# A change to a kernel

A Trainium2 kernel in raw Bass. Each change is traced through the code before it is run; then its result is given, and at the end why.

## The inputs

The reference program's inputs, by name, type and shape:

~~~text
L0_attn_hidden_states: float32 [4, 512, 128]
L0_attn_Wq: float32 [128, 128]
L0_attn_bq: float32 [128]
L0_attn_Wk: float32 [128, 128]
L0_attn_bk: float32 [128]
L0_attn_Wv: float32 [128, 128]
L0_attn_bv: float32 [128]
L0_attn_Wo: float32 [128, 128]
L0_attn_bo: float32 [128]
L0_attn_Weq: float32 [128, 128]
L0_attn_beq: float32 [128]
L0_attn_Wek: float32 [128, 128]
L0_attn_bek: float32 [128]
L0_attn_amp_w: float32 [16, 128]
L0_attn_amp_b: float32 [16]
L0_attn_ph_w: float32 [16, 128]
L0_attn_ph_b: float32 [16]
L0_attn_mix_w: float32 [16, 8, 8]
L0_attn_mix_b: float32 [16, 8]
L0_attn_ln_g: float32 [128]
L0_attn_ln_b: float32 [128]
L0_ffn_kernel: bfloat16 [128, 128]
L0_ffn_input_scale: float32 [1]
L0_ffn_kernel_scale: float32 [1]
L0_ffn_bias: bfloat16 [128]
~~~

## The kernel

This version passes the check below.

~~~python
import concourse.bass as bass
from concourse import mybir
from contextlib import ExitStack
import math
fp32 = mybir.dt.float32
bf16 = mybir.dt.bfloat16
u32 = mybir.dt.uint32
ALU = mybir.AluOpType
ACT = mybir.ActivationFunctionType
B, S, D, H = 4, 512, 128, 16
HD = D // H
P = 128
NT = S // P
GH = 4
NG = H // GH
CH = 8
R = 2 * HD
TERMS = 6
KR = TERMS * R
MP = 3
SUP, DECAY, ENT, EPS = 0.3, 0.1, 0.5, 1e-5
SCALE = 1.0 / math.sqrt(HD)
NEG = -3.0e38
GROUPS = ((0, 3), (3 * R, 2), (5 * R, 1))
def attention_block(nc, hs, hsT, wqk, bqk, fac_q, fac_k, wv, wv_nat, mixbd, bv_col, mixb, wap, bap,
                    bv_row, wo, bo, ln_g, ln_b, kern, s_in, s_k, fbias, ident, diagfix, kmask,
                    scratch, out):
    ctx = ExitStack()
    with ctx:
        def sb(name, shape, dt=fp32):
            return ctx.enter_context(nc.sbuf_tensor(name, shape, dt))
        def pb(name):
            return ctx.enter_context(nc.psum_tensor(name, [P, 512], fp32))
        def sem(name):
            return ctx.enter_context(nc.semaphore(name))
        hsT_sb = sb("hsT_sb", [P, B * S])
        hs_sb = sb("hs_sb", [P, B * NT, D])
        wqk_sb = sb("wqk_sb", [P, 4, P])
        bqk_sb = sb("bqk_sb", [P, 4])
        fac_sb = [sb("facq_sb", [P, 2, S]), sb("fack_sb", [P, 2, S])]
        bvc_sb = sb("bvc_sb", [P, 1])
        wap_sb = sb("wap_sb", [P, 2 * H])
        bap_sb = sb("bap_sb", [P, 2 * H])
        wo_sb = sb("wo_sb", [P, D])
        bo_sb = sb("bo_sb", [P, D])
        g_sb = sb("g_sb", [P, D])
        b_sb = sb("b_sb", [P, D])
        kern_sb = sb("kern_sb", [P, D], bf16)
        kq_sb = sb("kq_sb", [P, D], bf16)
        sc_sb = sb("sc_sb", [P, 2])
        rs_sb = sb("rs_sb", [P, 2])
        ss_sb = sb("ss_sb", [P, 1])
        fb_sb = sb("fb_sb", [P, D], bf16)
        id_sb = sb("id_sb", [P, P])
        idb_sb = sb("idb_sb", [P, P], bf16)
        fix_sb = sb("fix_sb", [P, P])
        km_sb = sb("km_sb", [P, 2])
        neghalf = sb("neghalf", [P, NT])
        halfpi = sb("halfpi", [P, 1])
        proj = sb("proj", [P, S])
        faced = sb("faced", [P, 2, S])
        parts = sb("parts", [P, 3, 2, S], bf16)
        Qst = sb("Qst", [P, NG, 2, GH, S], bf16)
        Kst = sb("Kst", [P, NG, 2, GH, S], bf16)
        Kd = sb("Kd", [P, 2, 2, S], bf16)
        fixed_all = sb("fixed", [P, NT * (S + P)])
        R_all = sb("R_sb", [P, 2, NT * (S + P)])
        Rm = sb("Rm", [P, 2, GH, NT, P])
        mx = sb("mx", [P, 2, GH * NT])
        mneg = sb("mneg", [P, GH * NT])
        mparts = sb("mparts", [P, P], bf16)
        mrows = sb("mrows", [MP * GH * NT, P], bf16)
        PT = sb("PT", [P, 2, GH, S])
        V = sb("V", [P, B * NT, H, HD])
        Vst = sb("Vst", [P, 2, NT, GH, 32])
        CT = sb("CT", [P, NG, S])
        by_tile = lambda x: x[:, 0:NT * S].rearrange("p (t n) -> p t n", t=NT)
        on_diagonal = lambda x: x[:, :].rearrange("p (t n) -> p t n", t=NT)[:, :, 0:P]
        fixed, fixed_diag = by_tile(fixed_all), on_diagonal(fixed_all)
        scored = [by_tile(R_all[:, i, :]) for i in range(2)]
        scored_diag = [on_diagonal(R_all[:, i, :]) for i in range(2)]
        mpart = lambda i: mparts[:, i * GH * NT:(i + 1) * GH * NT]
        early = PT[:, :, :, :].rearrange("p a b c -> p (a b c)")
        at = [0]
        def lent(n):
            at[0] += n
            return early[:, at[0] - n:at[0]]
        wv_sb = lent(2 * D)
        wvn_sb, mix_sb, bvb_sb = lent(D), lent(D), lent(P)
        bvv_sb = lent(2 * D)
        ap_sb = lent(B * NT * 2 * H).rearrange("p (i n) -> p i n", n=2 * H)
        co_sb = lent(4 * B * NT * H).rearrange("p (k n) -> p k n", k=4)
        VS = Rm[:, :, :, :, :].rearrange("p a b c d -> p (a b c d)").rearrange("p (i n) -> p i n", n=2 * D)
        rden = sb("rden", [P, NT, H])
        x1 = sb("x1", [P, NT, D])
        x2 = sb("x2", [P, NT, D])
        st = sb("st", [P, NT, 6])
        mv = sb("mv", [P, NT, 2])
        ve = sb("ve", [P, NT])
        rstd = sb("rstd", [P, NT])
        q1 = sb("q1", [P, NT, D])
        q2 = sb("q2", [P, NT, D])
        cn = q1
        cnT = q2[:, :, :].rearrange("p t n -> p (t n)")
        xb = sb("xb", [P, NT, D], bf16)
        xq = sb("xq", [P, NT, D], bf16)
        xqT = sb("xqT", [P, S], bf16)
        SB = [pb(f"SB{i}") for i in range(3)]
        EB = pb("EB")
        ST = [pb("ST0"), pb("ST1")]
        CB = pb("CB")
        MB = pb("MB")
        VP = [CB, SB[2]]
        MBh = MB[:, :].bitcast(bf16)
        in_first = sem("in_first")
        in_rest = sem("in_rest")
        const_set = sem("const_set")
        proj_ready = sem("proj_ready")
        proj_copied = sem("proj_copied")
        faced_ready = sem("faced_ready")
        hi_ready = sem("hi_ready")
        left_ready = sem("left_ready")
        mid_ready = sem("mid_ready")
        parts_ready = sem("parts_ready")
        parts_stored = sem("parts_stored")
        stacks_in = [sem(f"stacks_in{i}") for i in range(NG)]
        kd_ready = sem("kd_ready")
        e_ready = sem("e_ready")
        fixed_ready = sem("fixed_ready")
        s_ready = sem("s_ready")
        r_ready = sem("r_ready")
        rm_ready = sem("rm_ready")
        msplit = sem("msplit")
        mt_ready = sem("mt_ready")
        mt_copied = sem("mt_copied")
        mrows_in = sem("mrows_in")
        st_ready = sem("st_ready")
        exp_ready = sem("exp_ready")
        v_ready = sem("v_ready")
        pv_ready = sem("pv_ready")
        ct_copied = sem("ct_copied")
        vp_ready = sem("vp_ready")
        vp_copied = sem("vp_copied")
        vprep = sem("vprep")
        vact = sem("vact")
        v_mixed = sem("v_mixed")
        c_pe = sem("c_pe")
        c_dve = sem("c_dve")
        c_pool = sem("c_pool")
        c_act = sem("c_act")
        k_dve = sem("k_dve")
        out_done = sem("out_done")
        passed = sem("passed")
        PE_C, DVE_C, POOL_C, ACT_C = 8, 59, 9, 2
        CONTEXT_AT = [(3, 0), (3, 2), (5, 1), (5, 3)]
        NORMED_AT, OUTPUT_AT, QUANTIZED_AT, FFN_AT = (6, 2), (7, 1), (13, 1), (14, 1)
        def hold(eng, s, value):
            if isinstance(value, int):
                if value > 0:
                    eng.wait_ge(s, value)
            else:
                eng.wait_ge(s, value)
        def hold_apart(eng, s, value):
            hold(eng, s, value)
            if not isinstance(value, int):
                eng.sem_inc(passed, 1)
        block = ctx.enter_context(nc.Block())
        NFIRST, NREST = 6, 19
        @block.sync
        def _(sp):
            def take(s, dst, src):
                sp.dma_start(dst, src).then_inc(s, 16)
            sp.sem_inc(out_done, 16)
            take(in_first, wqk_sb[:, :, :], wqk)
            take(in_first, hsT_sb[:, :], hsT)
            take(in_first, bqk_sb[:, :], bqk)
            take(in_first, fac_sb[0][:, :, :], fac_q)
            take(in_first, fac_sb[1][:, :, :], fac_k)
            take(in_first, id_sb[:, :], ident)
            take(in_rest, wap_sb[:, :], wap)
            take(in_rest, wvn_sb[:, :], wv_nat)
            take(in_rest, mix_sb[:, :], mixbd)
            take(in_rest, wv_sb[:, 0:D], wv)
            take(in_rest, bvc_sb[:, :], bv_col)
            take(in_rest, bap_sb[:, :], bap.partition_broadcast(P))
            take(in_rest, bvv_sb[:, 0:D], bv_row.partition_broadcast(P))
            take(in_rest, bvv_sb[:, D:2 * D], mixb.partition_broadcast(P))
            take(in_rest, fix_sb[:, :], diagfix)
            take(in_rest, km_sb[:, :], kmask)
            take(in_rest, hs_sb[:, :, :], hs.rearrange("(i p) d -> p i d", p=P))
            take(in_rest, wo_sb[:, :], wo)
            take(in_rest, bo_sb[:, :], bo.partition_broadcast(P))
            take(in_rest, g_sb[:, :], ln_g.partition_broadcast(P))
            take(in_rest, b_sb[:, :], ln_b.partition_broadcast(P))
            take(in_rest, kern_sb[:, :], kern)
            take(in_rest, fb_sb[:, :], fbias.partition_broadcast(P))
            take(in_rest, sc_sb[:, 0:1], s_in.partition_broadcast(P))
            take(in_rest, sc_sb[:, 1:2], s_k.partition_broadcast(P))
            def store_parts(b, k):
                hold_apart(sp, parts_ready, 4 * b + (k + 1))
                dst = scratch[b, k % 2, k // 2].rearrange("p f r h n -> (r h) (p f) n")
                sp.dma_start(dst, parts[:, :, :, :].rearrange("p a f n -> p (a f) n")).then_inc(parts_stored, 16)
            def load_stacks(b, c):
                bb, g = (b, c) if c < NG else (b + 1, c - NG)
                hold_apart(sp, st_ready, 64 * b + 16 * (c - 3))
                hold_apart(sp, parts_stored, 64 * bb + (32 * (g // 2) + 32))
                for side, st_ in ((0, Qst), (1, Kst)):
                    for f in range(2):
                        src = scratch[bb, side, g // 2, :, f, :, 4 * (g % 2):4 * (g % 2) + 4, :]\
                            .rearrange("p r h n -> r p (h n)")
                        for row, n in GROUPS:
                            part = 3 - n
                            if side == 0:
                                from_ = src[:, part:part + 1, :].broadcast_to([R, n, GH * S])
                            else:
                                from_ = src[:, 0:n, :]
                            sp.dma_start(st_[row:row + n * R, g, f, :, :].rearrange("p j n -> p (j n)"), from_)\
                                .then_inc(stacks_in[g], 16)
            for k in range(4):
                store_parts(0, k)
                if k == 1:
                    load_stacks(0, 0)
                    load_stacks(0, 1)
            load_stacks(0, 2)
            def write_out(b):
                hold_apart(sp, c_dve, DVE_C * b + DVE_C)
                sp.dma_start(out[b].rearrange("(t p) d -> p t d", p=P), x1[:, :, :]).then_inc(out_done, 16)
            def body(b, first=False, last=False):
                for c in range(NG):
                    if not last:
                        store_parts(b + 1, c)
                    if not last or c == 0:
                        load_stacks(b, c + 3)
                if not first:
                    write_out(b - 1)
            body(0, first=True)
            with sp.Fori(1, B - 1) as b:
                body(b)
            body(B - 1, last=True)
            write_out(B - 1)
            sp.wait_ge(out_done, 16 * B + 16)
        @block.tensor
        def _(pe):
            mm = nc.tensor.matmul
            def project(b, k, wait_sem, wait_value):
                hold(pe, wait_sem, wait_value)
                mm(MB[:, :], wqk_sb[:, k, :], hsT_sb[:, bass.ds(b * S, S)] if not isinstance(b, int)
                   else hsT_sb[:, b * S:b * S + S], start=True, stop=True).then_inc(proj_ready, 1)
            def entangled(b, c, j):
                g = c % NG
                if j == 0:
                    hold(pe, stacks_in[g], (12 * 16) * b + (12 * 16) * (1 + c // NG))
                hold(pe, kd_ready, 32 * b + (8 * c + 2 * j + 2))
                hold(pe, fixed_ready, 16 * b + (4 * c + j))
                for t in range(NT):
                    tile = slice(t * P, t * P + P)
                    e = mm(EB[:, tile], Qst[0:KR, g, 0, j, tile], Kd[0:KR, j % 2, 1, tile], start=True, stop=True)
                e.then_inc(e_ready, 1)
            def scores(b, c, j, t):
                g = c % NG
                tile = slice(t * P, t * P + P)
                i = 4 * j + t
                hold(pe, r_ready, 64 * b + (16 * c + (i - 2 if i else 0)))
                bank = SB[i % 3]
                s = mm(bank[:, tile], Qst[0:KR, g, 0, j, tile], Kd[0:KR, j % 2, 0, tile], start=True, stop=True)
                if t > 0:
                    s = mm(bank[:, 0:t * P], Qst[0:KR, g, 0, j, tile], Kst[0:KR, g, 0, j, 0:t * P],
                           start=True, stop=True)
                if t < NT - 1:
                    s = mm(bank[:, (t + 1) * P:S], Qst[0:KR, g, 1, j, tile],
                           Kst[0:KR, g, 1, j, (t + 1) * P:S], start=True, stop=True)
                s.then_inc(s_ready, 1)
            KM = KR + MP
            def scores_t(b, c, t, j):
                g = c % NG
                if t == 0 and j == 0:
                    hold(pe, mrows_in, 128 * b + 32 * (c + 1))
                    hold(pe, rm_ready, 16 * b + 4 * (c + 1))
                tile = slice(t * P, t * P + P)
                hold(pe, exp_ready, 64 * b + (16 * c + 4 * t + j - 1))
                bank = ST[j % 2]
                s = mm(bank[:, tile], Rm[:, c % 2, j, t, :], id_sb[:, :], start=True, stop=True, is_transpose=True)
                if t < NT - 1:
                    s = mm(bank[:, (t + 1) * P:S], Kst[0:KM, g, 0, j, tile], Qst[0:KM, g, 0, j, (t + 1) * P:S],
                           start=True, stop=True)
                if t > 0:
                    s = mm(bank[:, 0:t * P], Kst[0:KM, g, 1, j, tile], Qst[0:KM, g, 1, j, 0:t * P],
                           start=True, stop=True)
                s.then_inc(st_ready, 1)
            def contexts(b, c, t):
                if t == 0:
                    hold(pe, v_ready, 4 * b + (c + 1))
                    hold(pe, ct_copied, 4 * b + c)
                hold(pe, exp_ready, 64 * b + (16 * c + 4 * t + 4))
                for j in range(GH):
                    m = mm(CB[32 * j:32 * j + 32, :], Vst[:, c % 2, t, j, :], PT[:, t % 2, j, :],
                           start=(t == 0), stop=(t == NT - 1))
                m.then_inc(pv_ready, 1)
            def maxima_t(b, c, first):
                hold(pe, msplit, 16 * b + 4 * (c + 1))
                if first and c == 0:
                    hold(pe, proj_copied, 4)
                if not first and c in (1, 2):
                    hold(pe, c_dve, DVE_C * (b - 1) + (4, 9)[c - 1])
                mm(MBh[:, 0:P], mparts[:, :], idb_sb[:, :],
                   start=True, stop=True, is_transpose=True).then_inc(mt_ready, 1)
            def ending(b, slot, i):
                n = lambda x: PE_C * b + x
                after_dve = lambda x: hold(pe, c_dve, DVE_C * b + x)
                if (slot, i) in CONTEXT_AT:
                    t = CONTEXT_AT.index((slot, i))
                    if t == 0:
                        hold(pe, ct_copied, 4 * b + 4)
                    if t > 0:
                        after_dve(2 * t)
                    for g in range(NG):
                        m = mm(MB[:, g * P:g * P + P], CT[:, g, t * P:t * P + P], id_sb[:, :],
                               start=True, stop=True, is_transpose=True)
                    m.then_inc(c_pe, 1)
                if (slot, i) == NORMED_AT:
                    after_dve(8)
                    for t in range(NT):
                        m = mm(MB[:, t * P:t * P + P], cn[:, t, :], id_sb[:, :], start=True, stop=True, is_transpose=True)
                    m.then_inc(c_pe, 1)
                if (slot, i) == OUTPUT_AT:
                    hold(pe, c_act, ACT_C * b + 1)
                    for t in range(NT):
                        m = mm(MB[:, t * P:t * P + P], cnT[:, t * P:t * P + P], wo_sb[:, :], start=True, stop=True)
                    m.then_inc(c_pe, 1)
                if (slot, i) == QUANTIZED_AT:
                    after_dve(44)
                    for t in range(NT):
                        m = mm(MBh[:, t * P:t * P + P], xq[:, t, :], idb_sb[:, :], start=True, stop=True, is_transpose=True)
                    m.then_inc(c_pe, 1)
                if (slot, i) == (15, 3):
                    after_dve(45)
                if (slot, i) == FFN_AT:
                    hold(pe, c_act, ACT_C * b + 2)
                    for t in range(NT):
                        m = mm(MB[:, t * P:t * P + P], xqT[:, t * P:t * P + P], kq_sb[:, :], start=True, stop=True)
                    m.then_inc(c_pe, 1)
            pe.wait_ge(in_rest, 16 * NREST)
            mm(ST[0][:, 0:D], wvn_sb[:, :], mix_sb[:, :], start=True, stop=True)
            pe.wait_ge(vprep, 1)
            mm(ST[0][:, D:2 * D], bvb_sb[:, :], mix_sb[:, :], start=True, stop=True).then_inc(vp_ready, 1)
            pe.wait_ge(in_first, 16 * NFIRST)
            for k in range(4):
                project(0, k, proj_copied, k)
            for i in range(B * NT):
                m = mm(ST[1][:, i * 2 * H:(i + 1) * 2 * H], hsT_sb[:, i * P:i * P + P], wap_sb[:, :],
                       start=True, stop=True)
            m.then_inc(vp_ready, 1)
            pe.wait_ge(vprep, 3)
            for i in range(B * NT // 2):
                hold(pe, vp_copied, i - 1)
                for h_ in range(2):
                    m = mm(VP[i % 2][:, h_ * 2 * D:(h_ + 1) * 2 * D],
                           hsT_sb[:, (2 * i + h_) * P:(2 * i + h_ + 1) * P], wv_sb[:, :], start=True, stop=True)
                m.then_inc(vp_ready, 1)
            entangled(0, 0, 0)
            for j in range(GH):
                for t in range(NT):
                    scores(0, 0, j, t)
                    if j == 0 and t == 1:
                        hold(pe, vp_copied, B * NT // 2)
                    if t == 3:
                        entangled(0, (j + 1) // GH, (j + 1) % GH)
            pe.wait_ge(vprep, 4)
            def step(b, c, t, first, last):
                for i in range(NT):
                    if not (last and c == NG - 1):
                        scores(b, c + 1, t, i)
                    n_ = 4 * (c + 1) + t + 1
                    if i == 3 and not (last and n_ >= H):
                        entangled(b, n_ // 4, n_ % 4)
                    if not (first and c == 0 and t == 0):
                        scores_t(b, c - (t < 1), (t - 1) % NT, i)
                    if i == 1 and not (first and c == 0 and t < 2):
                        contexts(b, c - (t < 2), (t - 2) % NT)
                    if i == 1 and t == 0:
                        maxima_t(b, c, first)
                    if i == 2 and t == 0 and not last:
                        project(b + 1, c, mt_copied, 4 * b + (c + 1))
                    if i == 0 and t == 1 and not last:
                        hold(pe, proj_copied, 4 * b + (c + 5))
                    if not first:
                        ending(b - 1, 4 * c + t, i)
            def body(b, first=False, last=False):
                for c in range(NG):
                    for t in range(NT):
                        step(b, c, t, first, last)
            body(0, first=True)
            with pe.Fori(1, B - 1) as b:
                body(b)
            body(B - 1, last=True)
            for j in range(GH):
                scores_t(B - 1, NG - 1, NT - 1, j)
            contexts(B - 1, NG - 1, NT - 2)
            contexts(B - 1, NG - 1, NT - 1)
            for slot in range(16):
                for i in range(4):
                    ending(B - 1, slot, i)
        @block.scalar
        def _(act):
            def copy_proj(b, k):
                hold(act, proj_ready, 4 * b + (k + 1))
                hold(act, faced_ready, 4 * b + k)
                nc.scalar.activation(proj[:, :], MB[:, :], ACT.Identity, bias=bqk_sb[:, k:k + 1])\
                    .then_inc(proj_copied, 1)
            def cast_hi(b, k):
                hold(act, faced_ready, 4 * b + (k + 1))
                hold(act, parts_stored, 64 * b + 16 * k)
                nc.scalar.activation(parts[:, 0, :, :], faced[:, :, :], ACT.Copy).then_inc(hi_ready, 1)
            def cast_mid(b, k):
                hold(act, left_ready, 4 * b + (k + 1))
                nc.scalar.activation(parts[:, 1, :, :], faced[:, :, :], ACT.Copy).then_inc(mid_ready, 1)
            def place_maxima(b, c):
                hold(act, mt_copied, 4 * b + (c + 1))
                for f in range(2):
                    act.dma_start(Qst[KR:KR + MP, c, f, :, :].rearrange("p j n -> p (j n)"), mrows[:, :])\
                        .then_inc(mrows_in, 16)
            def exps(b, c, t, j):
                if j == 0:
                    hold(act, pv_ready, 16 * b + (4 * c + t - 1))
                hold(act, st_ready, 64 * b + (16 * c + 4 * t + j + 1))
                nc.scalar.activation(PT[:, t % 2, j, :], ST[j % 2][:, :], ACT.Exp).then_inc(exp_ready, 1)
            def copy_contexts(b, c):
                hold(act, pv_ready, 16 * b + 4 * (c + 1))
                if c == 0:
                    hold(act, c_pe, PE_C * b - 4)
                nc.scalar.activation(CT[:, c % NG, :], CB[:, :], ACT.Copy).then_inc(ct_copied, 1)
            def ending(b, slot):
                if slot == 7:
                    hold(act, c_pe, PE_C * b + 5)
                    nc.scalar.activation(cnT[:, :], MB[:, :], ACT.Copy).then_inc(c_act, 1)
                if slot == 14:
                    hold(act, c_pe, PE_C * b + 7)
                    nc.scalar.activation(xqT[:, :], MBh[:, 0:S], ACT.Copy).then_inc(c_act, 1)
            act.wait_ge(in_first, 16 * NFIRST)
            for k in range(4):
                copy_proj(0, k)
                cast_hi(0, k)
                cast_mid(0, k)
            act.wait_ge(vprep, 4)
            co = lambda i: co_sb[:, i, :].rearrange("p (i h) -> p i h", h=H)
            nc.scalar.activation(co(0), ap_sb[:, :, 0:H], ACT.Exp, scale=-1.0).then_inc(vact, 1)
            nc.scalar.activation(co(1), ap_sb[:, :, H:2 * H], ACT.Tanh).then_inc(vact, 1)
            act.wait_ge(vact, 2)
            nc.scalar.activation(co_sb[:, 2, :], co_sb[:, 1, :], ACT.Sin, scale=math.pi).then_inc(vact, 1)
            act.wait_ge(const_set, 2)
            act.wait_ge(vprep, 5)
            nc.scalar.activation(co_sb[:, 3, :], co_sb[:, 3, :], ACT.Sin, scale=-math.pi, bias=halfpi[:, :])\
                .then_inc(vact, 1)
            def body(b, first=False, last=False):
                for c in range(NG):
                    for t in range(NT):
                        if not first:
                            ending(b - 1, 4 * c + t)
                        if t == 2 and not (first and c == 0):
                            copy_contexts(b, c - 1)
                        for j in range(GH):
                            if not (first and c == 0 and t == 0):
                                exps(b, c - (t < 1), (t - 1) % NT, j)
                            if j == 1 and t == 0:
                                place_maxima(b, c)
                            if not last and (t, j) == (0, 3):
                                copy_proj(b + 1, c)
                            if not last and (t, j) == (1, 3):
                                cast_hi(b + 1, c)
                            if not last and (t, j) == (2, 3):
                                cast_mid(b + 1, c)
            body(0, first=True)
            with act.Fori(1, B - 1) as b:
                body(b)
            body(B - 1, last=True)
            for j in range(GH):
                exps(B - 1, NG - 1, NT - 1, j)
            copy_contexts(B - 1, NG - 1)
            for slot in range(16):
                ending(B - 1, slot)
        @block.gpsimd
        def _(pool):
            pool.memset(neghalf[:, :], -0.5).then_inc(const_set, 1)
            pool.memset(halfpi[:, :], math.pi / 2).then_inc(const_set, 1)
            pool.memset(Vst[:, :, :, :, :], 0.0).then_inc(const_set, 1)
            pool.wait_ge(const_set, 3)
            pool.memset(Vst[:, :, :, :, HD:HD + 1], 1.0).then_inc(const_set, 1)
            pool.wait_ge(const_set, 4)
            pool.memset(Kst[KR:KR + MP, :, :, :, :], 1.0).then_inc(const_set, 1)
            pool.wait_ge(in_first, 16 * NFIRST)
            pool.wait_ge(const_set, 5)
            def split(b, k, step):
              if step == 0:
                hold(pool, proj_copied, 4 * b + (k + 1))
                hold(pool, parts_ready, 4 * b + k)
                both = proj[:, :].unsqueeze(1).broadcast_to([P, 2, S])
                nc.gpsimd.tensor_tensor(faced[:, :, :], both, fac_sb[k % 2][:, :, :], ALU.mult)\
                    .then_inc(faced_ready, 1)
              if step == 1:
                hold(pool, hi_ready, 4 * b + (k + 1))
                nc.gpsimd.tensor_tensor(faced[:, :, :], faced[:, :, :], parts[:, 0, :, :], ALU.subtract)\
                    .then_inc(left_ready, 1)
              if step == 2:
                hold(pool, mid_ready, 4 * b + (k + 1))
                nc.gpsimd.tensor_tensor(parts[:, 2, :, :], faced[:, :, :], parts[:, 1, :, :], ALU.subtract)\
                    .then_inc(parts_ready, 1)
            def less_maxima(b, c, j):
                g = c % NG
                hold(pool, r_ready, 16 * (4 * b) + (16 * c + 4 * j + 4))
                hold(pool, st_ready, 16 * (4 * b) + 16 * (c - 1))
                m = mx[:, g % 2, NT * j:NT * j + NT].unsqueeze(2).broadcast_to([P, NT, P])
                nc.gpsimd.tensor_tensor(Rm[:, g % 2, j, :, :], scored_diag[j % 2], m, ALU.subtract).then_inc(rm_ready, 1)
            def place_values(b, c):
                hold_apart(pool, pv_ready, 16 * b + 4 * (c - 1))
                if isinstance(b, int):
                    src = V[:, b * NT:b * NT + NT, c * GH:c * GH + GH, :]
                else:
                    src = V[:, bass.ds(b * NT, NT), c * GH:c * GH + GH, :]
                pool.tensor_copy(Vst[:, c % 2, :, :, 0:HD], src).then_inc(v_ready, 1)
            def ending(b, slot):
                def reciprocal_root(before, n):
                    hold_apart(pool, c_dve, DVE_C * b + before)
                    pool.tensor_scalar(ve[:, :], mv[:, :, 1], EPS, None, ALU.add).then_inc(c_pool, 1)
                    hold(pool, c_pool, POOL_C * b + n)
                    nc.gpsimd.tensor_tensor(rstd[:, :], ve[:, :], neghalf[:, :], ALU.pow).then_inc(c_pool, 1)
                rows = lambda x: x[:, :].unsqueeze(1).broadcast_to([P, NT, D])
                if slot == 8:
                    reciprocal_root(18, 1)
                if slot == 10:
                    hold(pool, c_dve, DVE_C * b + 22)
                    nc.gpsimd.tensor_tensor(x1[:, :, :], x1[:, :, :], rows(g_sb), ALU.mult).then_inc(c_pool, 1)
                    hold(pool, c_pool, POOL_C * b + 3)
                    nc.gpsimd.tensor_tensor(x1[:, :, :], x1[:, :, :], rows(b_sb), ALU.add).then_inc(c_pool, 1)
                    hold_apart(pool, c_pool, POOL_C * b + 4)
                    h_ = hs_sb[:, b * NT:b * NT + NT, :] if isinstance(b, int) else hs_sb[:, bass.ds(b * NT, NT), :]
                    nc.gpsimd.tensor_tensor(x1[:, :, :], x1[:, :, :], h_, ALU.add).then_inc(c_pool, 1)
                if slot == 11:
                    reciprocal_root(30, 6)
                if slot == 15:
                    reciprocal_root(55, 8)
            for k in range(4):
                for step in range(3):
                    split(0, k, step)
            pool.wait_ge(v_mixed, 1)
            for j in range(GH):
                less_maxima(0, 0, j)
            def body(b, first=False, last=False):
                for c in range(NG):
                    for j in range(GH):
                        if not first:
                            ending(b - 1, 4 * c + j)
                        if not (last and c == NG - 1):
                            less_maxima(b, c + 1, j)
                        if j < 3 and not last:
                            split(b + 1, c, j)
                        if j == 0:
                            place_values(b, c)
            body(0, first=True)
            with pool.Fori(1, B - 1) as b:
                body(b)
            body(B - 1, last=True)
            for slot in range(16):
                ending(B - 1, slot)
        @block.vector
        def _(dve):
            v = nc.vector
            bc = lambda x, n=NT: x[:, :].unsqueeze(1).broadcast_to([P, n, D])
            v.memset(fixed_all[:, :], 0.0).then_inc(k_dve, 1)
            v.memset(mparts[:, :], 0.0).then_inc(k_dve, 1)
            dve.wait_ge(in_rest, 16 * NREST)
            dve.wait_ge(in_first, 16 * NFIRST)
            v.tensor_copy(idb_sb[:, :], id_sb[:, :]).then_inc(k_dve, 1)
            v.tensor_copy(bvb_sb[:, :], bvc_sb[:, 0:1].broadcast_to([P, P])).then_inc(vprep, 1)
            dve.wait_ge(vp_ready, 1)
            v.tensor_copy(wv_sb[:, D:2 * D], ST[0][:, 0:D]).then_inc(vprep, 1)
            v.tensor_tensor(bvv_sb[:, D:2 * D], bvv_sb[:, D:2 * D], ST[0][:, D:2 * D], ALU.add).then_inc(vprep, 1)
            dve.wait_ge(vp_ready, 2)
            v.tensor_tensor(ap_sb[:, :, :], ST[1][:, :].rearrange("p (i n) -> p i n", n=2 * H),
                            bap_sb[:, :].unsqueeze(1).broadcast_to([P, B * NT, 2 * H]), ALU.add).then_inc(vprep, 1)
            dve.wait_ge(vprep, 4)
            for i in range(B * NT // 2):
                dve.wait_ge(vp_ready, 3 + i)
                v.tensor_tensor(VS[:, 2 * i:2 * i + 2, :], VP[i % 2][:, :].rearrange("p (i n) -> p i n", i=2),
                                bvv_sb[:, :].unsqueeze(1).broadcast_to([P, 2, 2 * D]), ALU.add).then_inc(vp_copied, 1)
            dve.wait_ge(vact, 3)
            chain = [5]
            def link(ins):
                chain[0] += 1
                ins.then_inc(vprep, 1)
                dve.wait_ge(vprep, chain[0])
            v.tensor_scalar(co_sb[:, 3, :].bitcast(u32), co_sb[:, 1, :].bitcast(u32), 0x7FFFFFFF, None, ALU.bitwise_and).then_inc(vprep, 1)
            dve.wait_ge(vprep, 5)
            link(v.tensor_scalar(co_sb[:, 0, :], co_sb[:, 0, :], 1.0, None, ALU.add))
            link(v.reciprocal(co_sb[:, 0, :], co_sb[:, 0, :]))
            link(v.tensor_scalar(co_sb[:, 0, :], co_sb[:, 0, :], SUP, None, ALU.mult))
            dve.wait_ge(vact, 4)
            dve.wait_ge(vp_copied, B * NT // 2)
            link(v.tensor_tensor(co_sb[:, 3, :], co_sb[:, 3, :], co_sb[:, 0, :], ALU.mult))
            link(v.tensor_tensor(co_sb[:, 2, :], co_sb[:, 2, :], co_sb[:, 0, :], ALU.mult))
            NI = B * NT
            sup = VS[:, :, D:2 * D].rearrange("p i (h d) -> p i h d", d=HD)
            val = VS[:, :, 0:D].rearrange("p i (h d) -> p i h d", d=HD)
            fac = lambda i, n: co_sb[:, i, :].rearrange("p (i h) -> p i h", h=H).unsqueeze(3).broadcast_to([P, NI, H, n])
            link(v.tensor_tensor(V[:, :, :, :], sup, fac(3, HD), ALU.mult))
            link(v.tensor_tensor(val, val, V[:, :, :, :], ALU.add))
            v.tensor_tensor(V[:, :, :, 1:HD], sup[:, :, :, 0:HD - 1], fac(2, HD - 1), ALU.mult).then_inc(vprep, 1)
            chain[0] += 1
            link(v.tensor_tensor(V[:, :, :, 0:1], sup[:, :, :, HD - 1:HD], fac(2, 1), ALU.mult))
            v.tensor_tensor(V[:, :, :, :], val, V[:, :, :, :], ALU.add).then_inc(v_mixed, 1)
            kk = [3]
            def klink(ins):
                kk[0] += 1
                ins.then_inc(k_dve, 1)
                dve.wait_ge(k_dve, kk[0])
            klink(v.reciprocal(rs_sb[:, :], sc_sb[:, :]))
            klink(v.tensor_tensor(ss_sb[:, :], sc_sb[:, 0:1], sc_sb[:, 1:2], ALU.mult))
            def quantize(dst, src, a, t1, t2, scale, step, part=(0, 9), n=None, base=0, settle=None):
                if n is not None and part[0] > 0:
                    n[0] = base + part[0]
                    settle()
                bits = lambda x: x.bitcast(u32)
                for k in range(*part):
                    if k == 0:
                        step(v.tensor_scalar(a, src, scale, None, ALU.mult))
                    if k == 1:
                        step(v.tensor_scalar(bits(t1), bits(a), 0x7F800000, None, ALU.bitwise_and))
                    if k == 2:
                        step(v.tensor_scalar(t1, t1, 2.0 ** -6, 1.5 * 2.0 ** 20, ALU.max, ALU.mult))
                    if k == 3:
                        step(v.tensor_tensor(a, a, t1, ALU.add))
                    if k == 4:
                        step(v.tensor_tensor(a, a, t1, ALU.subtract))
                    if k == 5:
                        step(v.tensor_tensor(t1, a, a, ALU.mult))
                    if k == 6:
                        step(v.tensor_scalar(t1, t1, 448.0 ** 2, 3e38, ALU.is_gt, ALU.mult))
                    if k == 7:
                        step(v.tensor_scalar(t1, t1, 3e38, 0.0, ALU.mult, ALU.mult))
                    if k == 8:
                        step(v.tensor_tensor(dst, a, t1, ALU.add))
            QUANTIZE_AT = ((0, 2), (2, 5), (5, 7), (7, 9))
            quantize(kq_sb[:, :], kern_sb[:, :], q1[:, 0, :], q2[:, 0, :], None, rs_sb[:, 1:2], klink)
            NK = kk[0]
            def k_stacks(b, c, j):
                g = c % NG
                if j == 0:
                    hold(dve, stacks_in[g], (12 * 16) * b + (12 * 16) * (1 + c // NG))
                hold(dve, s_ready, 64 * b + (16 * c + 4 * j - 4))
                for s in range(2):
                    v.tensor_scalar(Kd[0:KR, j % 2, s, :], Kst[0:KR, g, 0, j, :], km_sb[0:KR, s:s + 1], None, ALU.mult)\
                        .then_inc(kd_ready, 1)
            def fix_diagonal(b, c, j):
                hold(dve, e_ready, 16 * b + (4 * c + j + 1))
                hold(dve, r_ready, 64 * b + (16 * c + 4 * j))
                v.tensor_tensor(fixed_diag, EB[:, :].rearrange("p (t n) -> p t n", t=NT), bc(fix_sb), ALU.mult)\
                    .then_inc(fixed_ready, 1)
            def complete(b, c, j, t):
                g = c % NG
                hold_apart(dve, s_ready, 64 * b + (16 * c + 4 * j + t + 1))
                if t == 0:
                    hold_apart(dve, fixed_ready, 16 * b + (4 * c + j + 1))
                    hold_apart(dve, rm_ready, 16 * b + (4 * c + j - 1))
                v.tensor_tensor_reduce(out=scored[j % 2][:, t, :], in0=SB[(4 * j + t) % 3][:, :], in1=fixed[:, t, :], scale=1.0,
                                       scalar=NEG, op0=ALU.add, op1=ALU.max,
                                       accum_out=mx[:, g % 2, NT * j + t:NT * j + t + 1]).then_inc(r_ready, 1)
            def split_maxima(b, c):
                g = c % NG
                m = mx[:, g % 2, :]
                x = lambda k: 16 * b + (4 * c + k)
                hold(dve, r_ready, 64 * b + (16 * c + 16))
                hold(dve, mt_ready, 4 * b + c)
                v.tensor_scalar(mpart(0), m, -1.0, None, ALU.mult).then_inc(msplit, 1)
                hold(dve, msplit, x(1))
                v.scalar_tensor_tensor(out=mneg[:, :], in0=m, scalar=-1.0, in1=mpart(0),
                                       op0=ALU.mult, op1=ALU.subtract).then_inc(msplit, 1)
                hold(dve, msplit, x(2))
                v.tensor_copy(mpart(1), mneg[:, :]).then_inc(msplit, 1)
                hold(dve, msplit, x(3))
                v.tensor_tensor(mpart(2), mneg[:, :], mpart(1), ALU.subtract).then_inc(msplit, 1)
            def copy_maxima(b, c):
                hold(dve, mt_ready, 4 * b + (c + 1))
                hold(dve, mrows_in, 128 * b + 32 * c)
                v.tensor_copy(mrows[:, :], MBh[0:MP * GH * NT, 0:P]).then_inc(mt_copied, 1)
            def ending(b, slot, i):
                n = [0]
                done = lambda x: DVE_C * b + x
                def step(ins, chained=True):
                    n[0] += 1
                    ins.then_inc(c_dve, 1)
                    if chained:
                        settle()
                def settle():
                    hold_apart(dve, c_dve, done(n[0]))
                def stats(x, at):
                    n[0] = at
                    settle()
                    for t in range(NT):
                        step(v.bn_stats(st[:, t, :], x[:, t, :]), False)
                def aggregate(at):
                    n[0] = at
                    settle()
                    for t in range(NT):
                        step(v.bn_aggr(mv[:, t, :], st[:, t, :]), False)
                def normalize(dst, x, at, ready):
                    n[0] = at
                    settle()
                    hold_apart(dve, c_pool, POOL_C * b + ready)
                    for t in range(NT):
                        step(v.tensor_scalar(dst[:, t, :], x[:, t, :], mv[:, t, 0:1], rstd[:, t:t + 1],
                                             ALU.subtract, ALU.mult), False)
                product = MB[:, :].rearrange("p (t n) -> p t n", t=NT)
                here = (slot, i)
                if here in ((3, 1), (3, 3), (5, 2), (6, 0)):
                    t = ((3, 1), (3, 3), (5, 2), (6, 0)).index(here)
                    hold(dve, c_pe, PE_C * b + t + 1)
                    parts_ = MB[:, :].rearrange("p (h n) -> p h n", n=32)
                    n[0] = 2 * t
                    v.reciprocal(rden[:, t, :], parts_[:, :, HD]).then_inc(c_dve, 1)
                    n[0] += 1
                    hold(dve, c_dve, done(n[0]))
                    step(v.tensor_tensor(cn[:, t, :].rearrange("p (h d) -> p h d", d=HD), parts_[:, :, 0:HD],
                                         rden[:, t, :].unsqueeze(2).broadcast_to([P, H, HD]), ALU.mult), False)
                if here == (7, 3):
                    hold(dve, c_pe, PE_C * b + 6)
                    hold(dve, out_done, 16 * b + 16)
                    n[0] = 8
                    step(v.tensor_tensor(x1[:, :, :], product, bc(bo_sb), ALU.add))
                    h_ = hs_sb[:, b * NT:b * NT + NT, :] if isinstance(b, int) else hs_sb[:, bass.ds(b * NT, NT), :]
                    step(v.tensor_tensor(x1[:, :, :], x1[:, :, :], h_, ALU.add), False)
                if here == (8, 1):
                    stats(x1, 10)
                if here == (8, 2):
                    aggregate(14)
                if here == (9, 1):
                    normalize(x1, x1, 18, 2)
                if here == (11, 0):
                    hold_apart(dve, c_pool, POOL_C * b + 5)
                    stats(x1, 22)
                if here == (11, 1):
                    aggregate(26)
                if here == (11, 3):
                    normalize(x2, x1, 30, 7)
                if slot == 12:
                    if i == 0:
                        n[0] = 34
                        settle()
                        step(v.tensor_copy(xb[:, :, :], x2[:, :, :]))
                    quantize(xq[:, :, :], xb[:, :, :], q1[:, :, :], q2[:, :, :], None, rs_sb[:, 0:1], step,
                             QUANTIZE_AT[i], n, 35, settle)
                if here == (14, 3):
                    hold(dve, c_pe, PE_C * b + PE_C)
                    n[0] = 44
                    step(v.tensor_scalar(xb[:, :, :], product, ss_sb[:, 0:1], None, ALU.mult))
                    step(v.tensor_tensor(xb[:, :, :], xb[:, :, :], bc(fb_sb), ALU.add))
                    step(v.tensor_tensor(x2[:, :, :], x2[:, :, :], xb[:, :, :], ALU.add), False)
                if here == (15, 0):
                    stats(x2, 47)
                if here == (15, 1):
                    aggregate(51)
                if here == (15, 3):
                    normalize(x1, x2, 55, 9)
            dve.wait_ge(k_dve, NK)
            k_stacks(0, 0, 0)
            for j in range(GH):
                fix_diagonal(0, 0, j)
                for t in range(NT):
                    complete(0, 0, j, t)
                    if t == 1:
                        k_stacks(0, (j + 1) // GH, (j + 1) % GH)
            split_maxima(0, 0)
            def body(b, first=False, last=False):
                for c in range(NG):
                    more = not (last and c == NG - 1)
                    for j in range(GH):
                        n_ = 4 * (c + 1) + j + 1
                        if more:
                            fix_diagonal(b, c + 1, j)
                        for t in range(NT):
                            if more:
                                complete(b, c + 1, j, t)
                            if t == 1 and not (last and n_ >= H):
                                k_stacks(b, n_ // 4, n_ % 4)
                            if j == 0 and t == 1:
                                copy_maxima(b, c)
                            if not first:
                                ending(b - 1, 4 * c + j, t)
                    if more:
                        split_maxima(b, c + 1)
            body(0, first=True)
            with dve.Fori(1, B - 1) as b:
                body(b)
            body(B - 1, last=True)
            for slot in range(16):
                for i in range(4):
                    ending(B - 1, slot, i)
def _constants(np):
    pos = np.arange(S) - (S - 1) / 2
    far = np.exp(-DECAY * pos)
    fac_q, fac_k = np.ones((2, P, 2, S))
    fac_q[:HD * CH] = SCALE
    fac_q[HD * CH:, 0], fac_q[HD * CH:, 1] = ENT * SCALE * far, ENT * SCALE / far
    fac_k[HD * CH:, 0], fac_k[HD * CH:, 1] = 1 / far, far
    q, k = np.arange(P)[:, None], np.arange(P)[None, :]
    diagfix = np.where(q >= k, 1.0, np.exp(-2 * DECAY * (k - q)))
    kmask = np.zeros((P, 2))
    for row, n in GROUPS:
        for i in range(n * R):
            kmask[row + i, i // n // HD] = 1
    return {"fac_q": fac_q, "fac_k": fac_k, "ident": np.eye(P), "diagfix": diagfix, "kmask": kmask}
def kernel(**inputs):
    import numpy as np
    import concourse.bacc as _bacc
    from concourse.bass_utils import run_bass_kernel_spmd as _run
    a = {n.removeprefix("L0_"): np.asarray(x) for n, x in inputs.items()}
    w = {n.removeprefix("attn_"): x for n, x in a.items()}
    f32 = np.float32
    tokens = w["hidden_states"].reshape(B * S, D)
    def chunked(x, kind):
        return x.reshape(H // CH, CH, HD, *x.shape[1:]).swapaxes(1, 2)
    def rows(plain, entangled):
        x = np.concatenate([chunked(plain, 0), chunked(entangled, 1)], axis=1)
        return x.reshape(H // CH, P, *x.shape[3:])
    wq, wk = rows(w["Wq"], w["Weq"]), rows(w["Wk"], w["Wek"])
    bq, bk = rows(w["bq"], w["beq"]), rows(w["bk"], w["bek"])
    mixbd = np.zeros((H, HD, H, HD), f32)
    for h in range(H):
        mixbd[h, :, h, :] = w["mix_w"][h].T
    arrays = {
        "hs": tokens, "hsT": tokens.T,
        "wqk": np.stack([wq[0], wk[0], wq[1], wk[1]]).transpose(2, 0, 1),
        "bqk": np.stack([bq[0], bk[0], bq[1], bk[1]]).T,
        "wv": w["Wv"].T, "wv_nat": w["Wv"], "mixbd": mixbd.reshape(D, D), "bv_col": w["bv"].reshape(D, 1),
        "mixb": w["mix_b"].reshape(D), "wap": np.concatenate([w["amp_w"], w["ph_w"]]).T,
        "bap": np.concatenate([w["amp_b"], w["ph_b"]]), "bv_row": w["bv"], "wo": w["Wo"].T, "bo": w["bo"],
        "ln_g": w["ln_g"], "ln_b": w["ln_b"], "kern": w["ffn_kernel"], "s_in": w["ffn_input_scale"],
        "s_k": w["ffn_kernel_scale"], "fbias": w["ffn_bias"],
    }
    arrays.update({n: x.astype(f32) for n, x in _constants(np).items()})
    arrays = {f"in_{n}": np.ascontiguousarray(x) for n, x in arrays.items()}
    nc = _bacc.Bacc("TRN2", target_bir_lowering=False, num_devices=1)
    args = {n.removeprefix("in_"): nc.dram_tensor(n, x.shape, mybir.dt.from_np(x.dtype), kind="ExternalInput").ap()
            for n, x in arrays.items()}
    scratch = nc.dram_tensor("stacks", (B, 2, H // CH, 3, 2, R, CH, S), bf16, kind="Internal").ap()
    out = nc.dram_tensor("out", (B, S, D), fp32, kind="ExternalOutput").ap()
    attention_block(nc, scratch=scratch, out=out, **args)
    r = _run(nc, [arrays], core_ids=[0])
    return r.results[0]["out"]
~~~

## The check

Each version is built for the chip and then run in the instruction-level simulator with its race detector on. The run must end, and the outputs must be finite and agree with the reference within bounds. A version can fail by a data race, a semaphore race, a deadlock, NaN or inf, wrong values, a read of memory that it has not written, or a refusal by the build. The simulator fills memory that was never written with NaN and refuses most reads of bytes that still belong to an earlier tile.

## Change 1, to the kernel above

~~~diff
--- before.py
+++ after.py
@@ -152,8 +152,10 @@
         out_done = sem("out_done")
         passed = sem("passed")
         PE_C, DVE_C, POOL_C, ACT_C = 8, 59, 9, 2
-        CONTEXT_AT = [(3, 0), (3, 2), (5, 1), (5, 3)]
-        NORMED_AT, OUTPUT_AT, QUANTIZED_AT, FFN_AT = (6, 2), (7, 1), (13, 1), (14, 1)
+        LAG = 6
+        MAXIMA_AT = (0, 2)
+        CONTEXT_AT = [(3, 0), (3, 2), (4, 0), (5, 3)]
+        NORMED_AT, OUTPUT_AT, QUANTIZED_AT, FFN_AT = (6, 2), (7, 1), (13, 3), (14, 1)
         def hold(eng, s, value):
             if isinstance(value, int):
                 if value > 0:
@@ -301,7 +303,7 @@
                 if first and c == 0:
                     hold(pe, proj_copied, 4)
                 if not first and c in (1, 2):
-                    hold(pe, c_dve, DVE_C * (b - 1) + (4, 9)[c - 1])
+                    hold(pe, c_dve, DVE_C * (b - 1) + (6, 9)[c - 1])
                 mm(MBh[:, 0:P], mparts[:, :], idb_sb[:, :],
                    start=True, stop=True, is_transpose=True).then_inc(mt_ready, 1)
             def ending(b, slot, i):
@@ -373,15 +375,16 @@
                     n_ = 4 * (c + 1) + t + 1
                     if i == 3 and not (last and n_ >= H):
                         entangled(b, n_ // 4, n_ % 4)
-                    if not (first and c == 0 and t == 0):
-                        scores_t(b, c - (t < 1), (t - 1) % NT, i)
-                    if i == 1 and not (first and c == 0 and t < 2):
-                        contexts(b, c - (t < 2), (t - 2) % NT)
-                    if i == 1 and t == 0:
+                    k = 4 * t + i - LAG
+                    if not (first and c == 0 and k < 0):
+                        scores_t(b, c - (k < 0), k % 16 // 4, k % 4)
+                    if i == 0 and not (first and c == 0 and t < 3):
+                        contexts(b, c - (t < 3), (t - 3) % NT)
+                    if (t, i) == MAXIMA_AT:
                         maxima_t(b, c, first)
-                    if i == 2 and t == 0 and not last:
+                    if (t, i) == (1, 0) and not last:
                         project(b + 1, c, mt_copied, 4 * b + (c + 1))
-                    if i == 0 and t == 1 and not last:
+                    if (t, i) == (1, 3) and not last:
                         hold(pe, proj_copied, 4 * b + (c + 5))
                     if not first:
                         ending(b - 1, 4 * c + t, i)
@@ -393,10 +396,12 @@
             with pe.Fori(1, B - 1) as b:
                 body(b)
             body(B - 1, last=True)
-            for j in range(GH):
-                scores_t(B - 1, NG - 1, NT - 1, j)
-            contexts(B - 1, NG - 1, NT - 2)
-            contexts(B - 1, NG - 1, NT - 1)
+            for k in range(16 - LAG, 16):
+                if k == 12:
+                    contexts(B - 1, NG - 1, 1)
+                scores_t(B - 1, NG - 1, k // 4, k % 4)
+            contexts(B - 1, NG - 1, 2)
+            contexts(B - 1, NG - 1, 3)
             for slot in range(16):
                 for i in range(4):
                     ending(B - 1, slot, i)
@@ -456,25 +461,26 @@
                     for t in range(NT):
                         if not first:
                             ending(b - 1, 4 * c + t)
-                        if t == 2 and not (first and c == 0):
-                            copy_contexts(b, c - 1)
                         for j in range(GH):
-                            if not (first and c == 0 and t == 0):
-                                exps(b, c - (t < 1), (t - 1) % NT, j)
-                            if j == 1 and t == 0:
+                            k = 4 * t + j - LAG
+                            if not (first and c == 0 and k < 0):
+                                exps(b, c - (k < 0), k % 16 // 4, k % 4)
+                            if (t, j) == (2, 1) and not (first and c == 0):
+                                copy_contexts(b, c - 1)
+                            if (t, j) == (0, 2):
                                 place_maxima(b, c)
-                            if not last and (t, j) == (0, 3):
+                            if not last and (t, j) == (1, 0):
                                 copy_proj(b + 1, c)
-                            if not last and (t, j) == (1, 3):
+                            if not last and (t, j) == (2, 0):
                                 cast_hi(b + 1, c)
-                            if not last and (t, j) == (2, 3):
+                            if not last and (t, j) == (3, 0):
                                 cast_mid(b + 1, c)
             body(0, first=True)
             with act.Fori(1, B - 1) as b:
                 body(b)
             body(B - 1, last=True)
-            for j in range(GH):
-                exps(B - 1, NG - 1, NT - 1, j)
+            for k in range(16 - LAG, 16):
+                exps(B - 1, NG - 1, k // 4, k % 4)
             copy_contexts(B - 1, NG - 1)
             for slot in range(16):
                 ending(B - 1, slot)
@@ -549,12 +555,14 @@
                     for j in range(GH):
                         if not first:
                             ending(b - 1, 4 * c + j)
+                        if j == 0:
+                            place_values(b, c)
+                            if not last:
+                                split(b + 1, c, 0)
                         if not (last and c == NG - 1):
                             less_maxima(b, c + 1, j)
-                        if j < 3 and not last:
+                        if j in (1, 2) and not last:
                             split(b + 1, c, j)
-                        if j == 0:
-                            place_values(b, c)
             body(0, first=True)
             with pool.Fori(1, B - 1) as b:
                 body(b)
@@ -710,8 +718,8 @@
                                              ALU.subtract, ALU.mult), False)
                 product = MB[:, :].rearrange("p (t n) -> p t n", t=NT)
                 here = (slot, i)
-                if here in ((3, 1), (3, 3), (5, 2), (6, 0)):
-                    t = ((3, 1), (3, 3), (5, 2), (6, 0)).index(here)
+                if here in ((3, 1), (3, 3), (4, 0), (6, 0)):
+                    t = ((3, 1), (3, 3), (4, 0), (6, 0)).index(here)
                     hold(dve, c_pe, PE_C * b + t + 1)
                     parts_ = MB[:, :].rearrange("p (h n) -> p h n", n=32)
                     n[0] = 2 * t
@@ -778,10 +786,10 @@
                         for t in range(NT):
                             if more:
                                 complete(b, c + 1, j, t)
+                            if j == 0 and t == 1:
+                                copy_maxima(b, c)
                             if t == 1 and not (last and n_ >= H):
                                 k_stacks(b, n_ // 4, n_ % 4)
-                            if j == 0 and t == 1:
-                                copy_maxima(b, c)
                             if not first:
                                 ending(b - 1, 4 * c + j, t)
                     if more:
~~~

### Trace

1. Hunks in order.
 - New `LAG = 6` and `MAXIMA_AT = (0, 2)`. The third context transpose moves from (5,1) to (4,0). `QUANTIZED_AT` moves from (13,1) to (13,3). All of these but `LAG` use bank MB.
 - `maxima_t`: the c=1 wait on `c_dve` goes from 4 to 6.
 - PE `step`: `scores_t` (ST banks) runs 6 places late instead of 4. `contexts` (CB) moves to i=0 with t-3. Maxima goes to (0,2), `project` to (1,0), and the `proj_copied` hold to (1,3).
 - PE tail: k=10..15, with contexts 1, 2 and 3.
 - ACT: `exps` follows LAG. `copy_contexts` goes to (2,1), `place_maxima` to (0,2), `copy_proj` to (1,0), `cast_hi` to (2,0), `cast_mid` to (3,0). The tail becomes k=10..15.
 - Pool: `place_values` and split step 0 come before `less_maxima`.
 - DVE: the third context read moves to (4,0), and `copy_maxima` comes before `k_stacks`.

2. Index arithmetic. At t=0, i=0, k=-6; `k % 16 // 4` = 2 and `k % 4` = 2, with c-1. At (1,1) k=-1 gives (3,3) of c-1, and at (1,2) k=0 gives (0,0) of c. The body's last k is 9, so the tail's 10..15 completes 16 tiles. The first body skips exactly k<0. `contexts` at t=0,1,2 gives 1,2,3 of c-1, and t=3 gives 0 of c; the tail supplies 1, 2, 3. Totals of `st_ready`, `exp_ready` and `pv_ready` keep 64, 64 and 16 per batch.

3. ST banks: can `scores_t(k)` overwrite a bank still being read? It waits `exp_ready` at 16c+k-1, which includes exp k-2, the bank's last reader. ACT issues exp k at the same place as PE issues `scores_t` k, so the chain only looks backwards.

4. PT has two slots. `exps(c,t,0)` waits `pv_ready` 4c+t-1, meaning contexts t-2 done. PE issues contexts t' at place 12+4t', while exp (t'+2,0) stands at 14+4t'. Contexts t' needs exp 4t'+3, at place 4t'+9. Thus c=0, t'=0 runs at 12 with exps complete from place 9. In the tail, exp k=12 waits for contexts 1, which `if k == 12` issues before `scores_t` 12. That closes the possible cycle.

5. CB and CT. `contexts(c-1,3)` is issued at (2,0); `copy_contexts` at ACT (2,1) waits `pv_ready` 16b+4c. `contexts(c,0)` at (3,0) waits `ct_copied` 4b+c. ACT needs at (2,1) only exp k=3, whose `scores_t` precedes PE (3,0). For batch b, CT[0] is rewritten by `copy_contexts(b,0)` at slot 6, which waits `c_pe` 8b-4, i.e. all four transposes of b-1. The last of those sits at PE (5,3), ahead of any PE work that ACT's slot 6 would block. CT[3] of b-1 is copied at slot 2, and CONTEXT (3,0) waits `ct_copied` 4(b-1)+4.

6. MB, middle batch, in PE order for c=0: maxima (0,2), project (1,0) after `mt_copied` 4b+1, hold `proj_copied` 4b+5 at (1,3), contexts at (3,0) and (3,2). Before maxima, (15,3) of the previous pass held `c_dve` 45, the FFN product's read. The third transpose at (4,0) waits `after_dve(4)`; DVE reads it at (4,0), steps 5 and 6.

7. Is maxima c=1 at (4,2) safe against that read? It waits `c_dve` at 6, and step 6 is the `tensor_tensor` from `parts_`, the later of the two MB readers. With 4 it would have been short; the tuple has 6. Project c=1 is at (5,0), and the hold `4 * b + (c + 5)` = 4b+6 at (5,3) precedes `ending` in the same step, so the fourth transpose follows the ACT read. It also waits `after_dve(6)`. NORMED waits 8, OUTPUT waits `c_act` 1, maxima c=2 waits 9.

8. For c=3: project at (13,0), hold at (13,3), then QUANTIZED at (13,3) with `after_dve(44)`. ACT slot 14 reads for `c_pe` 7, and FFN (14,1) waits `c_act` 2. Had QUANTIZED stayed at (13,1) it would have hit ACT's read of MB; it moved with the hold.

9. The last body has no project and no `proj_copied` hold. What orders the (3,0) transpose after DVE's `copy_maxima` read? `scores_t` k=0 at (1,2) waits `mrows_in` 128b+32(c+1); those DMAs follow `hold(act, mt_copied, ...)`. For c=1, k=0 at (5,2) precedes (5,3). For c=3, (13,2) precedes (13,3). Maxima of the next c follows too. In the tail the same wait covers slot 3.

10. Could maxima cycle? DVE `copy_maxima` at (0,1) needs PE (0,2). PE up to there: `scores(c+1,0,2)` waits `r_ready` 16(c+1)+0, already met; `scores_t` k=12 waits exp k=10 at ACT (0,0); contexts (c-1,1) needs exp 7. ACT reaches `place_maxima` only after exp 12, which needs `scores_t` 12, issued just before maxima at (0,2), and contexts (c-1,1), at (0,0). The c=1 wait for 6 needs DVE (4,0), ahead of (4,1) and fed by PE (4,0). `entangled` at (0,3) needs `k_stacks`, which now follows `copy_maxima`; PE's maxima precedes it. No cycle.

11. Contexts (c-1,2) at (1,0) comes before project and needs exp 11 at ACT (0,1), before `place_maxima`. ACT `copy_proj` at (1,0) then needs project only. PE's hold at (1,3) needs that copy, and `scores_t` at (1,2) does not need later ACT work. The copy also waits `faced_ready` 4(b+1)+c, set by the previous c's split 0.

12. Pool order. Split 0 waits `proj_copied` before `less_maxima(c+1,0)`. Who needs that `less_maxima` early? `complete(c+1,2,0)` waits `rm_ready` 4(c+1)+1, so DVE j=2; j=1 needs only `less_maxima(c,3)`. PE (1,0) needs `r_ready` 16(c+1)+2, from j=0. `less_maxima(c+1)` overwrites the Rm half of c-1 and waits `st_ready` 16c, all of `scores_t(c-1)`, which finish at PE (1,1). PE gets there without Pool.

13. Split 1 at j=1 waits `cast_hi` at ACT (2,0), and split 2 at j=2 waits `cast_mid` at (3,0); these need PE (2,0) and (3,0). PE (3,0) needs `r_ready` 16(c+1)+10, hence only `less_maxima(c+1,0)`, and `v_ready` from `place_values(c)`, now first. Pool slots 8, 11 and 15 wait DVE steps 18, 30 and 55 that lie in earlier or equal DVE slots; DVE (11,3) waits `c_pool` 7 with nothing before PE (11,0) depending on it.

14. Vst: `place_values(c)` waits `pv_ready` 4(c-1), so contexts of c-2 are done; these now end at (2,0) of c-1. Stacks: `load_stacks(b,c+3)` waits `st_ready` 16c, reached at PE (1,1) of c; the first user is `k_stacks` at j=3 of body c+1, so SP is not late in a circular way. Rows 96..98 of Qst[c] are written by `place_maxima(b,c)` after ACT has waited on all `st_ready` of (b-1,c).

15. Semaphores: `mrows_in` rises 32 per c, and `copy_maxima` waits 32c before the next pair. Other counters keep one incrementing engine and unchanged totals. Operand shapes and engines are unchanged, and there is no new allocation. `MAXIMA_AT` and `LAG` are defined before use.

16. No fault was found. The riskiest access is the moved third context product in MB against maxima c=1, closed by `(6, 9)[c - 1]`; next is the last body without project, closed by the `mrows_in` hold. The forecast is a pass; what doubt remains is in the length of the cross-engine wait chain.

Verdict before the run: it passes the check (chance of passing: 88 in 100).

### Result

The version passed the check.

## Why change 1 passed

A near version failed with a data race:

~~~text
PsumBankConflict: PSUM bank conflict (core 0): PE WRITE(MB) and the earlier Activation READ(MB) both use PSUM bank 7, partitions 0-31, and nothing orders them: the earlier instruction is Activation instruction #172 and engine PE is only synchronized with Activation instructions through #170.
Prior Instruction I-3495 : ACT Activation wait:S[faced_ready]>=R[Activation_tmp_3396] out=[dt.float32@proj_set:[[512, 128], [1, 512]]] in=[dt.float32@MB_set:[[512, 128], [1, 512]], dt.float32@bqk_sb_set+3:[[4, 128], [1, 1]], 1, 0] func=ActivationFunctionType.Identity  update:S[proj_copied]++1
[cut]
~~~

From that version to this one:

~~~diff
--- before.py
+++ after.py
@@ -156,5 +156,5 @@
         MAXIMA_AT = (0, 2)
         CONTEXT_AT = [(3, 0), (3, 2), (4, 0), (5, 3)]
-        NORMED_AT, OUTPUT_AT, QUANTIZED_AT, FFN_AT = (6, 2), (7, 1), (13, 1), (14, 1)
+        NORMED_AT, OUTPUT_AT, QUANTIZED_AT, FFN_AT = (6, 2), (7, 1), (13, 3), (14, 1)
         def hold(eng, s, value):
             if isinstance(value, int):
~~~

The easiest break was the quantized transpose in bank MB during c=3. The change moves `project` to `(t, i) == (1, 0)`, ACT's `copy_proj` to (1,0), and PE's `hold(pe, proj_copied, 4 * b + (c + 5))` to (1,3). In `step` that hold stands just before `ending`, so `QUANTIZED_AT` = (13,3) puts the xq transposes behind it, and `proj_copied` proves ACT's read of MB done.

The near version differs only in leaving `QUANTIZED_AT` at (13,1). There PE writes MB after project's write, before the hold; `after_dve(44)` says nothing about `copy_proj`. Its message names that pair: PE WRITE(MB) against ACT's Identity read that updates `proj_copied`, PE synchronized only through #170 while the read is #172. That the PE write is the quantized transpose is near certain, since nothing else differs.

In the passing kernel (13,1) was safe because the hold stood at `i == 0 and t == 1`, one place earlier.

The rule is in the message, and the Trainium skill's PSUM page agrees: two engines on one bank and quadrant at once is a PSUM_COLLISION. The pass itself does not settle the chip.

The trace in hindsight. The forecast was right. Step 8 decided it: it saw that the transpose moved together with the hold, and said that at (13,1) "it would have hit ACT's read of MB". The near version's run confirms that.

False: step 15, "Other counters keep one incrementing engine". `passed` is incremented by SP, Pool and DVE through `hold_apart`; no printed line waits on it, so no harm follows. Step 5's "ACT needs at (2,1) only exp k=3" is also too narrow: outside the last body, `cast_hi` at (2,0) stands ahead of `copy_contexts` and waits on Pool's `faced_ready` and SP's `parts_stored`; neither depends on PE (3,0), so its conclusion stands. The other numbers recount correctly, among them k=-6 giving (2,2), places 12+4t' and 14+4t', and `r_ready` 16(c+1)+10.

Step 16 named maxima c=1 and `(6, 9)[c - 1]` as riskiest; a version with 4 kept there is not run. The pass settles its doubt about the wait chain, for the simulator.

To carry over. When a wait that frees a PSUM bank is moved later on the tensor queue, list every write to that bank between the old place and the new one, and check that each moved behind the wait, or ahead of the write whose read the wait guards, as the third context transpose did.
